# A change to a kernel

A Trainium2 kernel in raw Bass. Each change is traced through the code before it is run; then its result is given, and at the end why.

## The inputs

The reference program's inputs, by name, type and shape:

~~~text
r_dense_features: float32 [2048, 128]
ids: int32 [2048, 26]
tbl_0: float32 [1250, 128]
tbl_1: float32 [12500, 128]
tbl_2: float32 [1250, 128]
tbl_3: float32 [1250, 128]
tbl_4: float32 [125000, 128]
tbl_5: float32 [1250, 128]
tbl_6: float32 [1000, 128]
tbl_7: float32 [1000, 128]
tbl_8: float32 [1250, 128]
tbl_9: float32 [1000, 128]
tbl_10: float32 [12500, 128]
tbl_11: float32 [12500, 128]
tbl_12: float32 [1000, 128]
tbl_13: float32 [1250, 128]
tbl_14: float32 [1000, 128]
tbl_15: float32 [1000, 128]
tbl_16: float32 [1250, 128]
tbl_17: float32 [1000, 128]
tbl_18: float32 [1000, 128]
tbl_19: float32 [1250, 128]
tbl_20: float32 [1000, 128]
tbl_21: float32 [1000, 128]
tbl_22: float32 [12500, 128]
tbl_23: float32 [1250, 128]
tbl_24: float32 [12500, 128]
tbl_25: float32 [12500, 128]
W_top1: float32 [479, 512]
b_top1: float32 [512]
W_top2: float32 [512, 256]
b_top2: float32 [256]
W_top3: float32 [256, 1]
~~~

## The kernel

This version passes the check below. Lines that stand in the diff are not repeated here, as marked.

~~~python
import concourse.bass as bass
from concourse import mybir
from contextlib import ExitStack
BATCH = 2048
DIM = 128
TABLE_ROWS = [1250, 12500, 1250, 1250, 125000, 1250, 1000, 1000, 1250, 1000, 12500, 12500, 1000,
              1250, 1000, 1000, 1250, 1000, 1000, 1250, 1000, 1000, 12500, 1250, 12500, 12500]
N_TABLES = len(TABLE_ROWS)
FEATURES = N_TABLES + 1
HIDDEN1 = 512
HIDDEN2 = 256
TILE = 128
N_TILES = BATCH // TILE
# ... lines 14 to 20 stand in the diff
N_GATHERED = len(GATHERED_TABLES)
TABLE_ORDER = GATHERED_TABLES + ONEHOT_TABLES
SPLIT = N_GATHERED + 1
# ... lines 24 to 34 stand in the diff
CHUNK = 8
CHUNKS = GMM // CHUNK
PAIR_G = FEATURES - 1
PAIRS = FEATURES * (FEATURES - 1) // 2
PAIR_KT = -(-PAIRS // 128)
# ... lines 40 to 45 stand in the diff
        g = f
        while g < PAIR_G:
            n = min(PAIR_G - g, 128 - row % 128)
            moves.append((f, g, n, row // 128, row % 128))
            g += n
            row += n
    return moves
MOVES = pair_moves()
def w1_rows():
    place = [0] + [f + 1 for f in TABLE_ORDER]
    start = [f * (2 * FEATURES - f - 1) // 2 for f in range(FEATURES)]
    rows = []
    for i in range(FEATURES):
# ... lines 59 to 66 stand in the diff
    ALU = mybir.AluOpType
    ACT = mybir.ActivationFunctionType
    dense_v = dense.rearrange("(p t) d -> p t d", t=N_TILES)
    ids_v = ids.rearrange("(p t) f -> p (t f)", t=N_TILES)
    out_v = out.rearrange("(p t) o -> p (t o)", t=N_TILES)
    ctx = ExitStack()
    with ctx:
        def sb(name, shape, dt=fp32):
            return ctx.enter_context(nc.sbuf_tensor(name, shape, dt))
        def pb(name, shape):
            return ctx.enter_context(nc.psum_tensor(name, shape, fp32))
        def sem(name):
            return ctx.enter_context(nc.semaphore(name))
        ids_all = sb("ids_all", [128, N_TILES * N_TABLES], i32)
        ids_tile = sb("ids_tile", [128, SLOTS, N_GATHERED], i32)
        ids_cast = sb("ids_cast", [128, SLOTS, N_ONEHOT], fp32r)
# ... lines 83 to 103 stand in the diff
        ident = sb("ident", [128, 128])
        ident_r = sb("ident_r", [128, 128], fp32r)
        ps_t = [pb(f"ps_t{i}", [128, PER_BANK * TILE]) for i in range(2)]
        ps_g = [pb(f"ps_g{i}", [128, CHUNK, 128]) for i in range(2)]
        ps_m = [pb(f"ps_m{i}", [128, 512]) for i in range(2)]
        ids_loaded = sem("ids_loaded")
        ids_copied = sem("ids_copied")
        pool_passed = sem("pool_passed")
# ... lines 112 to 182 stand in the diff
        @block.gpsimd
        def _(pool):
            pool.memset(ident[:, :], 0.0).then_inc(ident_ready, 1)
            pool.wait_ge(ident_ready, 1)
            pool.affine_select(out=ident[:, :], in_=ident[:, :], compare_op=ALU.not_equal, fill=1.0,
                               base=0, pattern=[[-1, 128]], channel_multiplier=1).then_inc(ident_ready, 1)
            pool.iota(row_id_int[:, :], pattern=[[1, OH_ROWS]], base=0, channel_multiplier=OH_ROWS).then_inc(row_ids_made, 1)
            def gather(q, b, first=False):
                t = SLOTS * q + b
                if not first:
                    pool.wait_ge(transposed, T_BATCHES * (t - SLOTS + 1))
                    pool.sem_inc(pool_passed)
                pool.tensor_copy(ids_tile[:, b, :], ids_all[:, bass.ds(t * N_TABLES, N_GATHERED)]).then_inc(ids_copied, 1)
                pool.wait_ge(ids_copied, t + 1)
                pool.sem_inc(pool_passed)
                for f in range(N_GATHERED):
                    pool.indirect_dma_start(
                        out=emb[:, b, f, :], out_offset=None, in_=tables[GATHERED_TABLES[f]][:, :],
                        in_offset=bass.IndirectOffsetOnAxis(ap=ids_tile[:, b, f:f + 1], axis=0),
                    ).then_inc(gathered[b], 16)
            pool.wait_ge(ids_loaded, 16)
            for b in range(SLOTS):
                gather(0, b, first=True)
            with pool.Fori(1, GROUPS) as q:
                for b in range(SLOTS):
                    gather(q, b)
        @block.tensor
        def _(pe):
            def spread_ids(i):
                for b in range(SLOTS):
                    last = nc.tensor.matmul(ps_m[i % 2][:, b * TILE:(b + 1) * TILE],
                                            ids_cast[:, b, i:i + 1].to_broadcast([128, 128]), ident_r[:, :],
                                            start=True, stop=True)
                last.then_inc(ids_spread, 1)
            def spread_first_ids(q):
# ... lines 218 to 232 stand in the diff
                                ps_t[j % 2][:, k * GCOLS:(k + 1) * GCOLS], part[:, i, r * DIM:(r + 1) * DIM],
                                onehot[0:OH_PARTS, i % 2, r, :], start=(r == 0 and part is table_high),
                                stop=(r == OH_ROWS - 1 and part is table_low))
                    last.then_inc(onehot_used, 1)
                    if i + 2 < N_ONEHOT:
                        spread_ids(i + 2)
            def transposes(q, b):
                pe.wait_ge(gathered[b], 16 * N_GATHERED * (q + 1))
# ... lines 241 to 315 stand in the diff
                src = ids_all[:, bass.ds(q * SLOTS * N_TABLES, SLOTS * N_TABLES)].rearrange("p (b f) -> p b f", b=SLOTS)
# ... lines 317 to 428 stand in the diff
        a = inputs[name]
        if name == "ids":
            a = a[:, TABLE_ORDER]
        if name == "W_top1":
            a = a[w1_rows()]
        a = _np.ascontiguousarray(a)
# ... lines 435 to 441 stand in the diff
~~~

## The check

Each version is built for the chip and then run in the instruction-level simulator with its race detector on. The run must end, and the outputs must be finite and agree with the reference within bounds. A version can fail by a data race, a semaphore race, a deadlock, NaN or inf, wrong values, a read of memory that it has not written, or a refusal by the build. The simulator fills memory that was never written with NaN and refuses most reads of bytes that still belong to an earlier tile. The race detector takes semaphore waits and drains, with what follows from them, as order. Queue order serves between TensorE's matmuls and transposes, except in the row-tile case below; on another engine it does not order a compute instruction's write after an earlier compute instruction's read, whatever the distance. It also counts as data races, when nothing orders them, two engines on one PSUM bank and 32-partition quadrant, reads included; two matmuls from different row tiles of one tiling mode into one bank and quadrant; and two Pool instructions in which different Q7 cores both read or both write the same 16 partitions, the cores being counted from each operand's start partition. A wait on an engine's compute instruction covers its earlier compute instructions. Most reads of SBUF or PSUM bytes last written under another tensor's name are refused, padding included.

## Change 1, to the kernel above

~~~diff
--- before.py
+++ after.py
@@ -14,7 +14,7 @@
 SLOTS = 2
 GROUPS = N_TILES // SLOTS
 GCOLS = SLOTS * TILE
-N_ONEHOT = 8
+N_ONEHOT = 7
 SMALL = min(TABLE_ROWS)
 ONEHOT_TABLES = [f for f in range(N_TABLES) if TABLE_ROWS[f] == SMALL][:N_ONEHOT]
 GATHERED_TABLES = [f for f in range(N_TABLES) if f not in ONEHOT_TABLES]
@@ -24,11 +24,11 @@
 OH_ROWS = 8
 OH_PARTS = SMALL // OH_ROWS
 OH_PER_BANK = 512 // GCOLS
-OH_BANKS = N_ONEHOT // OH_PER_BANK
-STAGES = 6
+OH_BANKS = -(-N_ONEHOT // OH_PER_BANK)
 PER_BANK = 512 // TILE
 T_BATCHES = -(-SPLIT // PER_BANK)
 T_USES = OH_BANKS + SLOTS * T_BATCHES
+assert T_USES % 2 == 0
 ROWS = 32
 PACK = 128 // ROWS
 GMM = TILE // PACK
@@ -40,6 +40,10 @@
 KT1 = PAIR_KT + 1
 M1 = HIDDEN1 // 128
 M2 = HIDDEN2 // 128
+UNIT = OH_ROWS * DIM
+W1_UNITS = KT1 * HIDDEN1 // UNIT
+UNITS = N_ONEHOT + W1_UNITS + M1 * HIDDEN2 // UNIT
+STAGES = PAIR_G * GCOLS // UNIT
 def pair_moves():
     moves, row = [], 0
     for f in range(FEATURES - 1):
@@ -59,8 +63,11 @@
         for j in range(i + 1, FEATURES):
             f, g = sorted((place[i], place[j]))
             rows.append(start[f] + g - f - 1)
-    return rows + list(range(PAIRS, PAIRS + DIM))
-def build(nc, dense, ids, tables, w1, b1, w2, b2, w3, out):
+    unused = [0] * (PAIR_KT * 128 - PAIRS)
+    return rows + unused + list(range(PAIRS, PAIRS + DIM))
+def copies_before(n, bank):
+    return (n + 1 - bank) // 2
+def build(nc, dense, dense_t, ids, tables, w1, b1, w2, b2, w3, out):
     fp32 = mybir.dt.float32
     fp32r = mybir.dt.float32r
     i32 = mybir.dt.int32
@@ -83,21 +90,26 @@
         emb = sb("emb", [128, SLOTS, N_GATHERED, DIM])
         dns = sb("dns", [128, SLOTS, DIM])
         featT = sb("featT", [128, SLOTS, TILE, ROWS])
-        denseT = sb("denseT", [128, BATCH])
         gram_all = sb("gram", [128, PAIR_G * GCOLS])
         gram = gram_all[0:PAIR_G, :].rearrange("f (g n) -> f g n", g=PAIR_G)
-        stage = gram_all[0:OH_PARTS, 0:STAGES * OH_ROWS * DIM].rearrange("p (i n) -> p i n", i=STAGES)
+        stage = gram_all[:, 0:STAGES * UNIT].rearrange("p (i n) -> p i n", i=STAGES)
         table_high = sb("table_high", [OH_PARTS, N_ONEHOT, OH_ROWS * DIM], fp32r)
         table_low = sb("table_low", [OH_PARTS, N_ONEHOT, OH_ROWS * DIM], fp32r)
         row_id_int = sb("row_id_int", [128, OH_ROWS], i32)
         row_id = sb("row_id", [128, OH_ROWS])
         onehot = sb("onehot", [128, 2, OH_ROWS, GCOLS], fp32r)
-        pairsT = sb("pairsT", [128, PAIR_KT, GCOLS])
-        h1 = sb("h1", [128, M1, GCOLS])
+        x1 = sb("x1", [128, KT1, GCOLS])
+        x1_high = sb("x1_high", [128, KT1, GCOLS], fp32r)
+        x1_low = sb("x1_low", [128, KT1, GCOLS], fp32r)
+        h1 = sb("h1", [128, 2, GCOLS])
+        h1_high = sb("h1_high", [128, M1, GCOLS], fp32r)
+        h1_low = sb("h1_low", [128, M1, GCOLS], fp32r)
         h2 = sb("h2", [128, M2, GCOLS])
         y = sb("y", [128, N_TILES])
-        w1_sb = sb("w1_sb", [128, KT1, HIDDEN1])
-        w2_sb = sb("w2_sb", [128, M1, HIDDEN2])
+        w1_high = sb("w1_high", [128, KT1, HIDDEN1], fp32r)
+        w1_low = sb("w1_low", [128, KT1, HIDDEN1], fp32r)
+        w2_high = sb("w2_high", [128, M1, HIDDEN2], fp32r)
+        w2_low = sb("w2_low", [128, M1, HIDDEN2], fp32r)
         w3_sb = sb("w3_sb", [128, M2])
         b1_sb = sb("b1_sb", [128, M1])
         b2_sb = sb("b2_sb", [128, M2])
@@ -112,71 +124,94 @@
         sp_passed = sem("sp_passed")
         gathered = [sem(f"gathered{b}") for b in range(SLOTS)]
         dense_loaded = [sem(f"dense_loaded{b}") for b in range(SLOTS)]
-        weights_loaded = sem("weights_loaded")
         biases_loaded = sem("biases_loaded")
         ident_ready = sem("ident_ready")
         pads_zeroed = sem("pads_zeroed")
         row_ids_made = sem("row_ids_made")
         setup_done = sem("setup_done")
-        stage_loaded = [sem(f"stage_loaded{i}") for i in range(N_ONEHOT)]
-        high_made = sem("high_made")
-        low_made = sem("low_made")
+        unit_loaded = [sem(f"unit_loaded{i}") for i in range(UNITS)]
+        unit_high = sem("unit_high")
+        unit_low = sem("unit_low")
         ids_casted = sem("ids_casted")
         ids_spread = sem("ids_spread")
         onehot_made = sem("onehot_made")
         onehot_used = sem("onehot_used")
         transposed = sem("transposed")
-        feat_copied = sem("feat_copied")
+        bank_copied = [sem(f"bank_copied{i}") for i in range(2)]
         gram_made = sem("gram_made")
         gram_copied = sem("gram_copied")
         pairs_packed = sem("pairs_packed")
+        dense_packed = sem("dense_packed")
+        x1_high_made = sem("x1_high_made")
+        x1_low_made = sem("x1_low_made")
         h1_made = sem("h1_made")
         h1_copied = sem("h1_copied")
+        h1_low_made = sem("h1_low_made")
         h2_made = sem("h2_made")
         h2_copied = sem("h2_copied")
         y_made = sem("y_made")
         y_copied = sem("y_copied")
         out_stored = sem("out_stored")
+        def features(f, n):
+            return featT[:, :, :, f:f + n].rearrange("d b s f -> d f b s")
+        def transposed_batch(b, i):
+            n = OH_BANKS + b * T_BATCHES + i
+            k = min(PER_BANK, SPLIT - i * PER_BANK)
+            src = ps_t[n % 2][:, 0:k * TILE].rearrange("d (f s) -> d f s", f=k)
+            return n, src, features(i * PER_BANK, k)[:, :, b, :]
+        x1_tiles = [(128, 0, PAIR_KT - 1), (PAIRS - (PAIR_KT - 1) * 128, PAIR_KT - 1, PAIR_KT), (128, PAIR_KT, KT1)]
+        w1_half = KT1 // W1_UNITS
+        def unit(u):
+            if u < N_ONEHOT:
+                src = tables[ONEHOT_TABLES[u]].rearrange("(p k) d -> p k d", k=OH_ROWS)
+                return src, table_high[:, u, :], table_low[:, u, :]
+            if u < N_ONEHOT + W1_UNITS:
+                k = (u - N_ONEHOT) * w1_half
+                src = w1.rearrange("(k p) n -> p k n", p=128)[:, k:k + w1_half, :]
+                return src, w1_high[:, k:k + w1_half, :], w1_low[:, k:k + w1_half, :]
+            return w2.rearrange("(k p) n -> p k n", p=128), w2_high[:, :, :], w2_low[:, :, :]
+        def staged(u, like):
+            room = stage[0:like.shape[0], u % STAGES, :]
+            return room if len(like.shape) == 2 else room.rearrange("p (k n) -> p k n", k=like.shape[1])
         block = ctx.enter_context(nc.Block())
         @block.sync
         def _(sp):
             def load_dense(t, b):
                 sp.dma_start(dns[:, b, :], dense_v[:, bass.ds(t, 1), :]).then_inc(dense_loaded[b], 16)
-            def pack_pairs(q, first=False):
+            def pack_x1(q, first=False):
+                if not first:
+                    sp.wait_ge(x1_high_made, q)
+                    sp.sem_inc(sp_passed)
+                    sp.wait_ge(x1_low_made, q)
+                    sp.sem_inc(sp_passed)
+                sp.dma_start(x1[:, PAIR_KT, :], dense_t[:, bass.ds(q * GCOLS, GCOLS)]).then_inc(dense_packed, 16)
                 sp.wait_ge(gram_copied, SLOTS * CHUNKS * (q + 1))
                 sp.sem_inc(sp_passed)
-                if not first:
-                    sp.wait_ge(h1_made, M1 * q)
-                    sp.sem_inc(sp_passed)
                 for f, g, n, kt, row in MOVES:
-                    sp.dma_start(pairsT[row:row + n, kt, :], gram[f:f + 1, g:g + n, :]).then_inc(pairs_packed, 16)
+                    sp.dma_start(x1[row:row + n, kt, :], gram[f:f + 1, g:g + n, :]).then_inc(pairs_packed, 16)
             def next_dense(q):
                 for b in range(SLOTS):
                     sp.wait_ge(transposed, T_BATCHES * (SLOTS * q + b + 1))
                     sp.sem_inc(sp_passed)
                     load_dense(SLOTS * (q + 1) + b, b)
-            def load_table(i):
-                sp.dma_start(stage[:, i % STAGES, :], tables[ONEHOT_TABLES[i]].rearrange(
-                    "(p k) d -> p (k d)", k=OH_ROWS)).then_inc(stage_loaded[i], 16)
+            def load_unit(u):
+                src, high, _ = unit(u)
+                sp.dma_start(staged(u, src), src).then_inc(unit_loaded[u], 16)
             sp.dma_start(ids_all[:, :], ids_v).then_inc(ids_loaded, 16)
             for b in range(SLOTS):
                 load_dense(b, b)
-            for i in range(N_ONEHOT):
-                if i >= STAGES:
-                    sp.wait_ge(high_made, i - STAGES + 1)
-                    sp.wait_ge(low_made, i - STAGES + 1)
-                load_table(i)
-            for kt in range(PAIR_KT):
-                n = min(128, PAIRS - kt * 128)
-                sp.dma_start(w1_sb[0:n, kt, :], w1[kt * 128:kt * 128 + n, :]).then_inc(weights_loaded, 16)
-            sp.dma_start(w1_sb[:, PAIR_KT, :], w1[PAIRS:PAIRS + DIM, :]).then_inc(weights_loaded, 16)
-            sp.dma_start(w2_sb[:, :, :], w2.rearrange("(k p) n -> p k n", p=128)).then_inc(weights_loaded, 16)
+            for u in range(UNITS):
+                if u >= STAGES:
+                    sp.wait_ge(unit_high, u - STAGES + 1)
+                    sp.wait_ge(unit_low, u - STAGES + 1)
+                load_unit(u)
             next_dense(0)
-            pack_pairs(0, first=True)
+            sp.wait_ge(setup_done, 4)
+            pack_x1(0, first=True)
             with sp.Fori(1, GROUPS - 1) as q:
                 next_dense(q)
-                pack_pairs(q)
-            pack_pairs(GROUPS - 1)
+                pack_x1(q)
+            pack_x1(GROUPS - 1)
             sp.wait_ge(y_copied, GROUPS)
             sp.dma_start(out_v, y[:, :]).then_inc(out_stored, 16)
             sp.wait_ge(out_stored, 16)
@@ -218,15 +253,17 @@
                 pe.wait_ge(ids_casted, q + 1)
                 for i in range(2):
                     spread_ids(i)
+            def bank_free(q, n):
+                pe.wait_ge(bank_copied[n % 2], T_USES // 2 * q + n // 2)
             def onehot_products(q, first=False):
                 for i in range(N_ONEHOT):
                     j, k = i // OH_PER_BANK, i % OH_PER_BANK
                     pe.wait_ge(onehot_made, N_ONEHOT * q + i + 1)
                     if first:
-                        pe.wait_ge(high_made, i + 1)
-                        pe.wait_ge(low_made, i + 1)
+                        pe.wait_ge(unit_high, i + 1)
+                        pe.wait_ge(unit_low, i + 1)
                     if k == 0 and not (first and j < 2):
-                        pe.wait_ge(feat_copied, T_USES * q + j - 1)
+                        bank_free(q, j)
                     for r in range(OH_ROWS):
                         for part in (table_high, table_low):
                             last = nc.tensor.matmul(
@@ -241,75 +278,107 @@
                 pe.wait_ge(dense_loaded[b], 16 * (q + 1))
                 for i in range(T_BATCHES):
                     n = OH_BANKS + b * T_BATCHES + i
-                    pe.wait_ge(feat_copied, T_USES * q + n - 1)
+                    bank_free(q, n)
                     for k in range(min(PER_BANK, SPLIT - i * PER_BANK)):
                         f = i * PER_BANK + k
                         src = dns[:, b, :] if f == 0 else emb[:, b, f - 1, :]
                         last = nc.tensor.transpose(ps_t[n % 2][:, k * TILE:(k + 1) * TILE], src, ident[:, :])
                     last.then_inc(transposed, 1)
-            def gram_products(q, b, first=False):
-                pe.wait_ge(feat_copied, T_USES * q + OH_BANKS + T_BATCHES * (b + 1))
-                for c in range(CHUNKS):
-                    n = b * CHUNKS + c
-                    if not (first and n < 2):
-                        pe.wait_ge(gram_copied, SLOTS * CHUNKS * q + n - 1)
-                    for k in range(CHUNK):
-                        s = (c * CHUNK + k) * PACK
-                        last = nc.tensor.matmul(ps_g[n % 2][:, k, 0:PACK * PAIR_G], featT[:, b, s:s + PACK, :],
-                                                featT[:, b, s:s + PACK, 1:FEATURES], start=True, stop=True)
-                    last.then_inc(gram_made, 1)
+            def features_ready(q, b):
+                for bank in range(2):
+                    n = copies_before(OH_BANKS + T_BATCHES * (b + 1), bank)
+                    pe.wait_ge(bank_copied[bank], T_USES // 2 * q + n)
+            def gram_chunk(q, b, c, first=False):
+                n = b * CHUNKS + c
+                if not (first and n < 2):
+                    pe.wait_ge(gram_copied, SLOTS * CHUNKS * q + n - 1)
+                for k in range(CHUNK):
+                    s = (c * CHUNK + k) * PACK
+                    last = nc.tensor.matmul(ps_g[n % 2][:, k, 0:PACK * PAIR_G], featT[:, b, s:s + PACK, :],
+                                            featT[:, b, s:s + PACK, 1:FEATURES], start=True, stop=True)
+                last.then_inc(gram_made, 1)
+            def split_products(out, w_high, w_low, x_high, x_low, first, final):
+                nc.tensor.matmul(out, w_high, x_high, start=first, stop=False)
+                nc.tensor.matmul(out, w_high, x_low, start=False, stop=False)
+                return nc.tensor.matmul(out, w_low, x_high, start=False, stop=final)
             def layer1(q):
-                pe.wait_ge(pairs_packed, 16 * len(MOVES) * (q + 1))
+                pe.wait_ge(x1_high_made, q + 1)
+                pe.wait_ge(x1_low_made, q + 1)
                 for m in range(M1):
                     if m >= 2:
                         pe.wait_ge(h1_copied, M1 * q + m - 1)
                     for kt in range(KT1):
                         n = min(128, PAIRS - kt * 128) if kt < PAIR_KT else 128
-                        rhs = pairsT[0:n, kt, :] if kt < PAIR_KT else denseT[:, bass.ds(q * GCOLS, GCOLS)]
-                        last = nc.tensor.matmul(ps_m[m % 2][:, 0:GCOLS], w1_sb[0:n, kt, m * 128:(m + 1) * 128], rhs,
-                                                start=(kt == 0), stop=(kt == KT1 - 1))
+                        cols = slice(m * 128, (m + 1) * 128)
+                        last = split_products(ps_m[m % 2][:, 0:GCOLS], w1_high[0:n, kt, cols], w1_low[0:n, kt, cols],
+                                              x1_high[0:n, kt, :], x1_low[0:n, kt, :], kt == 0, kt == KT1 - 1)
                     last.then_inc(h1_made, 1)
-            def layers23(q):
+            def layer2(q):
+                pe.wait_ge(h1_copied, M1 * (q + 1))
+                pe.wait_ge(h1_low_made, M1 * (q + 1))
                 for m in range(M2):
-                    pe.wait_ge(h1_copied, M1 * (q + 1))
                     for kt in range(M1):
-                        last = nc.tensor.matmul(ps_m[m % 2][:, 0:GCOLS], w2_sb[:, kt, m * 128:(m + 1) * 128],
-                                                h1[:, kt, :], start=(kt == 0), stop=(kt == M1 - 1))
+                        cols = slice(m * 128, (m + 1) * 128)
+                        last = split_products(ps_m[m % 2][:, 0:GCOLS], w2_high[:, kt, cols], w2_low[:, kt, cols],
+                                              h1_high[:, kt, :], h1_low[:, kt, :], kt == 0, kt == M1 - 1)
                     last.then_inc(h2_made, 1)
+            def layer3(q):
                 pe.wait_ge(h2_copied, M2 * (q + 1))
                 for b in range(SLOTS):
                     for kt in range(M2):
-                        last = nc.tensor.matmul(ps_m[0][:, b:b + 1], h2[:, kt, b * TILE:(b + 1) * TILE],
+                        last = nc.tensor.matmul(ps_t[0][:, b:b + 1], h2[:, kt, b * TILE:(b + 1) * TILE],
                                                 w3_sb[:, kt:kt + 1], start=(kt == 0), stop=(kt == M2 - 1))
                 last.then_inc(y_made, 1)
-                pe.wait_ge(y_copied, q + 1)
+            pe.wait_ge(ident_ready, 2)
             pe.wait_ge(setup_done, 3)
             spread_first_ids(0)
             onehot_products(0, first=True)
             transposes(0, 0)
-            gram_products(0, 0, first=True)
+            features_ready(0, 0)
+            for c in range(CHUNKS):
+                gram_chunk(0, 0, c, first=True)
+            transposes(0, 1)
+            features_ready(0, 1)
+            gram_chunk(0, 1, 0)
             spread_first_ids(1)
-            transposes(0, 1)
-            gram_products(0, 1)
-            pe.wait_ge(weights_loaded, 16 * (KT1 + 1))
+            for c in range(1, CHUNKS):
+                gram_chunk(0, 1, c)
+            pe.wait_ge(unit_high, UNITS)
+            pe.wait_ge(unit_low, UNITS)
             with pe.Fori(1, GROUPS - 1) as q:
                 onehot_products(q)
                 transposes(q, 0)
-                gram_products(q, 0)
+                features_ready(q, 0)
+                for c in range(CHUNKS):
+                    gram_chunk(q, 0, c)
                 layer1(q - 1)
-                layers23(q - 1)
+                transposes(q, 1)
+                layer2(q - 1)
+                features_ready(q, 1)
+                gram_chunk(q, 1, 0)
+                layer3(q - 1)
                 spread_first_ids(q + 1)
-                transposes(q, 1)
-                gram_products(q, 1)
-            onehot_products(GROUPS - 1)
-            transposes(GROUPS - 1, 0)
-            gram_products(GROUPS - 1, 0)
-            layer1(GROUPS - 2)
-            layers23(GROUPS - 2)
-            transposes(GROUPS - 1, 1)
-            gram_products(GROUPS - 1, 1)
-            layer1(GROUPS - 1)
-            layers23(GROUPS - 1)
+                for c in range(1, CHUNKS):
+                    gram_chunk(q, 1, c)
+                pe.wait_ge(y_copied, q)
+            q = GROUPS - 1
+            onehot_products(q)
+            transposes(q, 0)
+            features_ready(q, 0)
+            for c in range(CHUNKS):
+                gram_chunk(q, 0, c)
+            layer1(q - 1)
+            transposes(q, 1)
+            layer2(q - 1)
+            features_ready(q, 1)
+            gram_chunk(q, 1, 0)
+            layer3(q - 1)
+            for c in range(1, CHUNKS):
+                gram_chunk(q, 1, c)
+            layer1(q)
+            layer2(q)
+            pe.wait_ge(y_copied, q)
+            layer3(q)
         @block.vector
         def _(dve):
             def cast_ids(q):
@@ -317,112 +386,160 @@
                 nc.vector.tensor_copy(ids_cast[:, :, :], src[:, :, N_GATHERED:N_TABLES]).then_inc(ids_casted, 1)
             def make_onehot(q, i):
                 dve.wait_ge(ids_spread, N_ONEHOT * q + i + 1)
-                if not (isinstance(q, int) and q == 0 and i < 2):
+                if i >= 2:
                     dve.wait_ge(onehot_used, N_ONEHOT * q + i - 1)
+                elif not (isinstance(q, int) and q == 0):
+                    dve.wait_ge(onehot_used, N_ONEHOT * (q - 1) + (N_ONEHOT - 1 - i) // 2 * 2 + i + 1)
                 nc.vector.tensor_tensor(
                     onehot[:, i % 2, :, :], ps_m[i % 2][:, 0:GCOLS].unsqueeze(1).to_broadcast([128, OH_ROWS, GCOLS]),
                     row_id[:, :].unsqueeze(2).to_broadcast([128, OH_ROWS, GCOLS]), ALU.is_equal).then_inc(onehot_made, 1)
-            def features(f, n):
-                return featT[:, :, :, f:f + n].rearrange("d b s f -> d f b s")
-            def copy_products(q, first=False):
-                if not first:
-                    dve.wait_ge(gram_made, SLOTS * CHUNKS * q)
-                for j in range(OH_BANKS):
-                    for i in range(OH_PER_BANK * j + 2, min(OH_PER_BANK * (j + 1) + 2, N_ONEHOT)):
-                        make_onehot(q, i)
-                    dve.wait_ge(onehot_used, N_ONEHOT * q + OH_PER_BANK * (j + 1))
-                    nc.vector.tensor_copy(
-                        features(SPLIT + OH_PER_BANK * j, OH_PER_BANK),
-                        ps_t[j % 2][:, :].rearrange("d (f b s) -> d f b s", f=OH_PER_BANK, b=SLOTS)).then_inc(feat_copied, 1)
-            def copy_transposes(q, b):
+            def copy_transposes(q, b, i):
+                n, src, dst = transposed_batch(b, i)
+                if n % 2 == 0:
+                    dve.wait_ge(transposed, SLOTS * T_BATCHES * q + b * T_BATCHES + i + 1)
+                    nc.vector.tensor_copy(dst, src).then_inc(bank_copied[0], 1)
+            def split_x1(q):
+                dve.wait_ge(x1_high_made, q + 1)
+                for p, k0, k1 in x1_tiles:
+                    last = nc.vector.tensor_sub(x1_low[0:p, k0:k1, :], x1[0:p, k0:k1, :],
+                                                x1_high[0:p, k0:k1, :].bitcast(fp32))
+                last.then_inc(x1_low_made, 1)
+            def split_h1(q, m):
+                dve.wait_ge(h1_copied, M1 * q + m + 1)
+                nc.vector.tensor_sub(h1_low[:, m, :], h1[:, m % 2, :],
+                                     h1_high[:, m, :].bitcast(fp32)).then_inc(h1_low_made, 1)
+            def group(q, mlp=True, following=True):
+                for i in range(2, N_ONEHOT):
+                    make_onehot(q, i)
+                if following:
+                    cast_ids(q + 1)
                 for i in range(T_BATCHES):
-                    n = OH_BANKS + b * T_BATCHES + i
-                    dve.wait_ge(transposed, SLOTS * T_BATCHES * q + b * T_BATCHES + i + 1)
-                    k = min(PER_BANK, SPLIT - i * PER_BANK)
-                    src = ps_t[n % 2][:, 0:k * TILE].rearrange("d (f s) -> d f s", f=k)
-                    if i == 0:
-                        nc.vector.tensor_copy(denseT[:, bass.ds(q * GCOLS + b * TILE, TILE)], src[:, 0, :])
-                    nc.vector.tensor_copy(features(i * PER_BANK, k)[:, :, b, :], src).then_inc(feat_copied, 1)
-            def first_onehots(q):
-                cast_ids(q)
-                for i in range(2):
-                    make_onehot(q, i)
+                    copy_transposes(q, 0, i)
+                if mlp:
+                    split_x1(q - 1)
+                    for m in range(M1 - 1):
+                        split_h1(q - 1, m)
+                for i in range(T_BATCHES):
+                    copy_transposes(q, 1, i)
+                    if i == 1 and mlp:
+                        split_h1(q - 1, M1 - 1)
+                if following:
+                    for i in range(2):
+                        make_onehot(q + 1, i)
             nc.vector.memset(featT[:, :, :, FEATURES:ROWS], 0.0).then_inc(setup_done, 1)
             dve.wait_ge(row_ids_made, 1)
             nc.vector.tensor_copy(row_id[:, :], row_id_int[:, :]).then_inc(setup_done, 1)
             dve.wait_ge(ident_ready, 2)
             nc.vector.tensor_copy(ident_r[:, :], ident[:, :]).then_inc(setup_done, 1)
+            nc.vector.memset(x1[:, PAIR_KT - 1, :], 0.0).then_inc(setup_done, 1)
             dve.wait_ge(ids_loaded, 16)
-            dve.wait_ge(setup_done, 3)
-            first_onehots(0)
-            for i in range(N_ONEHOT):
-                dve.wait_ge(high_made, i + 1)
-                nc.vector.tensor_sub(table_low[:, i, :], stage[:, i % STAGES, :],
-                                     table_high[:, i, :].bitcast(fp32)).then_inc(low_made, 1)
-            copy_products(0, first=True)
-            copy_transposes(0, 0)
-            first_onehots(1)
-            copy_transposes(0, 1)
+            dve.wait_ge(setup_done, 4)
+            cast_ids(0)
+            for i in range(2):
+                make_onehot(0, i)
+            for u in range(UNITS):
+                dve.wait_ge(unit_high, u + 1)
+                _, high, low = unit(u)
+                nc.vector.tensor_sub(low, staged(u, low), high.bitcast(fp32)).then_inc(unit_low, 1)
+            group(0, mlp=False)
             with dve.Fori(1, GROUPS - 1) as q:
-                copy_products(q)
-                copy_transposes(q, 0)
-                first_onehots(q + 1)
-                copy_transposes(q, 1)
-            copy_products(GROUPS - 1)
-            copy_transposes(GROUPS - 1, 0)
-            copy_transposes(GROUPS - 1, 1)
+                group(q)
+            group(GROUPS - 1, following=False)
+            split_x1(GROUPS - 1)
+            for m in range(M1):
+                split_h1(GROUPS - 1, m)
         @block.scalar
         def _(act):
             with nc.allow_non_contiguous_dma(reason="768 bias values, once"):
                 act.dma_start(b1_sb[:, :], b1.rearrange("(m p) -> p m", p=128)).then_inc(biases_loaded, 16)
                 act.dma_start(b2_sb[:, :], b2.rearrange("(m p) -> p m", p=128)).then_inc(biases_loaded, 16)
                 act.dma_start(w3_sb[:, :], w3.rearrange("(m p) o -> p (m o)", p=128)).then_inc(biases_loaded, 16)
-            for i in range(N_ONEHOT):
-                act.wait_ge(stage_loaded[i], 16)
-                nc.scalar.activation(table_high[:, i, :], stage[:, i % STAGES, :], ACT.Copy).then_inc(high_made, 1)
-            def copy_gram(q, b, first=False):
-                if b == 0 and not first:
-                    act.wait_ge(pairs_packed, 16 * len(MOVES) * q)
-                for c in range(CHUNKS):
-                    n = b * CHUNKS + c
-                    act.wait_ge(gram_made, SLOTS * CHUNKS * q + n + 1)
-                    cols = gram[:, :, b * TILE + c * CHUNK * PACK:b * TILE + (c + 1) * CHUNK * PACK]
-                    cols = cols.rearrange("f g (k s) -> f s k g", s=PACK)
-                    for s in range(PACK):
-                        last = nc.scalar.activation(
-                            cols[:, s, :, :], ps_g[n % 2][s * ROWS:s * ROWS + PAIR_G, :, s * PAIR_G:(s + 1) * PAIR_G],
-                            ACT.Copy)
-                    last.then_inc(gram_copied, 1)
-            def relu1(q):
+            for u in range(UNITS):
+                act.wait_ge(unit_loaded[u], 16)
+                _, high, _ = unit(u)
+                nc.scalar.activation(high, staged(u, high), ACT.Copy).then_inc(unit_high, 1)
+            def copy_products(q):
+                for j in range(OH_BANKS):
+                    k = min(OH_PER_BANK, N_ONEHOT - OH_PER_BANK * j)
+                    act.wait_ge(onehot_used, N_ONEHOT * q + OH_PER_BANK * j + k)
+                    nc.scalar.activation(
+                        features(SPLIT + OH_PER_BANK * j, k),
+                        ps_t[j % 2][:, 0:k * GCOLS].rearrange("d (f b s) -> d f b s", f=k, b=SLOTS),
+                        ACT.Copy).then_inc(bank_copied[j % 2], 1)
+            def copy_transposes(q, b):
+                for i in range(T_BATCHES):
+                    n, src, dst = transposed_batch(b, i)
+                    if n % 2 == 1:
+                        act.wait_ge(transposed, SLOTS * T_BATCHES * q + b * T_BATCHES + i + 1)
+                        nc.scalar.activation(dst, src, ACT.Copy).then_inc(bank_copied[1], 1)
+            def copy_gram(q, b, c):
+                n = b * CHUNKS + c
+                act.wait_ge(gram_made, SLOTS * CHUNKS * q + n + 1)
+                cols = gram[:, :, b * TILE + c * CHUNK * PACK:b * TILE + (c + 1) * CHUNK * PACK]
+                cols = cols.rearrange("f g (k s) -> f s k g", s=PACK)
+                for s in range(PACK):
+                    last = nc.scalar.activation(
+                        cols[:, s, :, :], ps_g[n % 2][s * ROWS:s * ROWS + PAIR_G, :, s * PAIR_G:(s + 1) * PAIR_G],
+                        ACT.Copy)
+                last.then_inc(gram_copied, 1)
+            def split_x1(q):
+                act.wait_ge(dense_packed, 16 * (q + 1))
+                act.wait_ge(pairs_packed, 16 * len(MOVES) * (q + 1))
+                for p, k0, k1 in x1_tiles:
+                    last = nc.scalar.activation(x1_high[0:p, k0:k1, :], x1[0:p, k0:k1, :], ACT.Copy)
+                last.then_inc(x1_high_made, 1)
+            def relu1(q, first=False):
                 for m in range(M1):
                     act.wait_ge(h1_made, M1 * q + m + 1)
-                    nc.scalar.activation(h1[:, m, :], ps_m[m % 2][:, 0:GCOLS], ACT.Relu,
+                    if not (first and m < 2):
+                        act.wait_ge(h1_low_made, M1 * q + m - 1)
+                    nc.scalar.activation(h1[:, m % 2, :], ps_m[m % 2][:, 0:GCOLS], ACT.Relu, bias=b1_sb[:, m:m + 1])
+                    nc.scalar.activation(h1_high[:, m, :], ps_m[m % 2][:, 0:GCOLS], ACT.Relu,
                                          bias=b1_sb[:, m:m + 1]).then_inc(h1_copied, 1)
             def relu2(q):
                 for m in range(M2):
                     act.wait_ge(h2_made, M2 * q + m + 1)
                     nc.scalar.activation(h2[:, m, :], ps_m[m % 2][:, 0:GCOLS], ACT.Relu,
                                          bias=b2_sb[:, m:m + 1]).then_inc(h2_copied, 1)
+            def copy_scores(q):
                 act.wait_ge(y_made, q + 1)
-                nc.scalar.activation(y[:, bass.ds(q * SLOTS, SLOTS)], ps_m[0][:, 0:SLOTS], ACT.Copy).then_inc(y_copied, 1)
-            act.wait_ge(low_made, N_ONEHOT)
-            for b in range(SLOTS):
-                copy_gram(0, b, first=True)
+                nc.scalar.activation(y[:, bass.ds(q * SLOTS, SLOTS)], ps_t[0][:, 0:SLOTS], ACT.Copy).then_inc(y_copied, 1)
+            def group(q, mlp=True, first_mlp=False):
+                copy_products(q)
+                copy_transposes(q, 0)
+                for c in range(CHUNKS):
+                    if mlp and c == CHUNKS // 2:
+                        split_x1(q - 1)
+                    copy_gram(q, 0, c)
+                if mlp:
+                    relu1(q - 1, first=first_mlp)
+                copy_transposes(q, 1)
+                if mlp:
+                    relu2(q - 1)
+                copy_gram(q, 1, 0)
+                if mlp:
+                    copy_scores(q - 1)
+                for c in range(1, CHUNKS):
+                    copy_gram(q, 1, c)
+            act.wait_ge(unit_low, UNITS)
+            group(0, mlp=False)
             act.wait_ge(biases_loaded, 48)
-            with act.Fori(1, GROUPS) as q:
-                copy_gram(q, 0)
-                relu1(q - 1)
-                relu2(q - 1)
-                copy_gram(q, 1)
+            group(1, first_mlp=True)
+            with act.Fori(2, GROUPS) as q:
+                group(q)
+            split_x1(GROUPS - 1)
             relu1(GROUPS - 1)
             relu2(GROUPS - 1)
+            copy_scores(GROUPS - 1)
 def kernel(**inputs):
     import numpy as _np
     import concourse.bacc as _bacc
     from concourse import mybir as _mybir
     from concourse.bass_utils import run_bass_kernel_spmd as _run
     nc = _bacc.Bacc("TRN2", target_bir_lowering=False, num_devices=1)
-    names = ["r_dense_features", "ids"] + [f"tbl_{f}" for f in range(N_TABLES)]
+    by_tile = _np.asarray(inputs["r_dense_features"]).reshape(TILE, N_TILES, DIM).transpose(2, 1, 0)
+    inputs["dense_t"] = by_tile.reshape(DIM, BATCH)
+    names = ["r_dense_features", "dense_t", "ids"] + [f"tbl_{f}" for f in range(N_TABLES)]
     names += ["W_top1", "b_top1", "W_top2", "b_top2", "W_top3"]
     arrays, args = {}, {}
     for name in names:
@@ -435,7 +552,7 @@
         arrays[f"in_{name}_dram"] = a
         args[name] = nc.dram_tensor(f"in_{name}_dram", a.shape, _mybir.dt.from_np(a.dtype), kind="ExternalInput").ap()
     out = nc.dram_tensor("out_0_dram", (BATCH, 1), _mybir.dt.float32, kind="ExternalOutput").ap()
-    build(nc, args["r_dense_features"], args["ids"], [args[f"tbl_{f}"] for f in range(N_TABLES)], args["W_top1"],
+    build(nc, args["r_dense_features"], args["dense_t"], args["ids"], [args[f"tbl_{f}"] for f in range(N_TABLES)], args["W_top1"],
           args["b_top1"], args["W_top2"], args["b_top2"], args["W_top3"], out)
     r = _run(nc, [arrays], core_ids=[0])
     return r.results[0]["out_0_dram"]
~~~

### Trace

1. The diff, hunk by hunk.
 - `N_ONEHOT` goes from 8 to 7. `OH_BANKS` is rounded up, and `UNIT`, `W1_UNITS`, `UNITS` and a derived `STAGES` are added.
 - `w1_rows` pads the weights; `dense_t` is a new input.
 - `denseT`, `pairsT`, `w1_sb` and `w2_sb` give way to `x1`, `h1` and weight high/low pairs; `stage` uses 128 partitions of `gram_all`.
 - Semaphores: `unit_*`, `bank_copied[2]`, `dense_packed`, `x1_*_made` and `h1_low_made` replace the old ones.
 - SP: `pack_x1` and `load_unit`. PE: `bank_free`, `features_ready`, `gram_chunk`, split layers, and scores in `ps_t[0]`.
 - DVE: even-bank copies and low parts. ACT: one-hot copies, odd-bank copies, high parts, and a new order around `copy_gram`.

2. Constants: 26 tables and 27 features give `N_GATHERED` 19, `SPLIT` 20, `T_BATCHES` 5, `OH_PER_BANK` 2, `OH_BANKS` 4 and `T_USES` 14, which is even. `PAIRS` is 351, `PAIR_KT` 3, `KT1` 4, `M1` 4, `M2` 2. `UNIT` is 1024, `W1_UNITS` 2, `UNITS` 7+2+1 = 10, `STAGES` 6656//1024 = 6. `GMM` is 32, so `CHUNKS` is 4. Padded `w1` has 351+33+128 = 512 rows, as `(k p)` needs.

3. Does SBUF still fit? The large terms in bytes: ids 1872, `emb` 19456, `dns` 1024, `featT` 32768, `gram_all` 26624, tables 57344, `onehot` 16384, three x1 buffers 12288, three h1 buffers 10240, `h2` 2048, w1 16384, w2 8192, identities 1024, small ones about 160. The total is about 205,800, against roughly 212,992 usable by the Trainium skill's SBUF page. It fits. PSUM is 2+4+2 = 8 banks.

4. Is a stage slot refilled early, or does `gram` overwrite it? Unit 6 reuses slot 0 after `unit_high` ≥ 1 and `unit_low` ≥ 1, so both readers are done. Before the first gram copy stands `act.wait_ge(unit_low, UNITS)`; each low part follows its high part. Closed.

5. Can `bank_copied[0]`, incremented by ACT and DVE, be met by the wrong increment? The uses of bank 0 are n = 0, 2 (ACT), then 4, 6, 8, 10, 12 (DVE). For n=4, `bank_free` waits 7q+2, and DVE cannot copy n=4 until PE has transposed it. Each use waits for its predecessor, so one increment at a time is open. `features_ready` asks 5 and 4 after nine copies, 7 and 7 after fourteen, which matches.

6. With an odd count, is `onehot` rewritten under a reader? For the next group, i=0 waits 7(q-1)+7, the use of i=6; i=1 waits 7(q-1)+6, the use of i=5. Both are the last readers of their slots. `cast_ids(q + 1)` follows `make_onehot(q,6)`, which waited for spread 7q+7, so `ids_cast` is free.

7. `ps_m` and `ps_t[0]`: layer 1 starts after all seven `onehot_made`; m=2 waits `h1_copied` 4q+1. Layer 2 waits for all four copies, and `layer3` waits for both h2 copies before the next spread. `layer3` writes `ps_t[0]` after `features_ready(q, 1)`, and the next group's use follows `pe.wait_ge(y_copied, q)`. Closed.

8. `featT` lost its DVE wait on `gram_made`. ACT's `copy_products(q)` follows its own `copy_gram(q-1,1,3)`, which waited for `gram_made` 8q. DVE's copies wait for a `transposed` that PE issues after the gram products of q-1, and that wait covers the earlier PE work. Closed.

9. `x1` and `h1`: `pack_x1(q)` waits `x1_high_made` q and `x1_low_made` q before rewriting, and the first pack follows `setup_done` 4. `relu1` for m waits `h1_low_made` 4q+m-1, the last reader of slot m%2. Row tile 2 is read only in rows 0 to 95, exclusive, which the moves fill.

10. `gram` lost a wait. The removed ACT lines are `if b == 0 and not first:` and `act.wait_ge(pairs_packed, 16 * len(MOVES) * q)`, ahead of the first chunk. The reader is SP's `sp.dma_start(x1[row:row + n, kt, :], gram[f:f + 1, g:g + n, :])`, which takes all 256 columns of each pair. Is there still an order between those reads for group q-1 and the writes of group q?

11. Group 1 on ACT runs `copy_products(1)`, `copy_transposes(1, 0)`, then the loop: `if mlp and c == CHUNKS // 2: split_x1(q - 1)`. With `CHUNKS` 4 this holds at c=2. So `copy_gram(1,0,0)` writes columns 0 to 31 and `copy_gram(1,0,1)` columns 32 to 63 before ACT reaches `pairs_packed` ≥ 16·len(MOVES). The moves of group 0 are issued after `gram_copied` ≥ 8, the end of group 0's copies; only their start is ordered.

12. Does another engine carry the order? `copy_gram(1,0,0)` waits `gram_made` 9, from PE's `gram_chunk(1,0,0)`. PE before that point waits `bank_copied`, `onehot_made`, `gathered`, `dense_loaded` and `gram_copied` 7. Group 1's `dense_loaded` comes from `next_dense(0)`, issued before `pack_x1(0)`. PE's `x1_high_made` wait stands in `layer1(0)`, after the four chunks. DVE reaches `split_x1(0)` only after its b=0 copies, and it is itself waiting for ACT's c=2. Pool waits only for `transposed`. ACT's `biases_loaded` concerns other DMAs. No path leads from `pairs_packed` to chunks 0 and 1.

13. A middle trip, q=4: `copy_gram(4,0,0)` needs `gram_made` 33, while the moves of group 3 are covered only by `pairs_packed` 16·len(MOVES)·4 at c=2. The last trip, q=7, is the same. `split_x1(7)` after the loop has no later gram write. Chunks 2 and 3 and all of b=1 are covered, so the exposure is 64 of 256 columns in groups 1 to 7.

14. Could a cycle stop the run sooner? SP's `pack_x1(q-1)` needs only group q-1's gram copies and earlier splits. ACT at c=2 then proceeds, DVE splits, PE runs `layer1`, and `relu1` gets its low parts from DVE in turn. DVE's last `split_h1` sits after n=10, whose predecessors are ready. No cycle appears.

15. Weighing: space, counters, PSUM reuse and start-up close. The gram write of chunks 0 and 1 against the still unfinished pack DMAs has no semaphore between them, whatever the timing. The Trainium skill's DMA page puts completion only in the full semaphore increment, so issue on SP gives none. The forecast is a data race on `gram` between ACT and the pack DMAs, first in group 1.

Verdict before the run: it fails with a data race (chance of passing: 4 in 100).

### Result

The version failed with a data race.

~~~text
RaceCondition: Single-core race (core 0)
WRITE(gram) without proper synchronization with prior op READ(gram) that updates pairs_packed to 16, but this WRITE only waited on pairs_packed >= 0. The prior op is SDMA packets on HWDGE queue of SP (qSPDynamicHW) engines 0,1,2,3,4,5,6,7,8,9,10,11,12 (#16 on engine 0).
Prior Instruction I-83 :  SP DMACopy out=[dt.float32@x1_set:[[1024, 26], [1, 1], [1, 256]]] in=[dt.float32@gram_set:[[6656, 1], [256, 26], [1, 256]]] queue=qSPDynamicHW mode=Copy oob_is_err=True cce_op=AluOpType.bypass single_packet=False ant_dge_precooked=False  update:S[pairs_packed]+=16
Current Instruction I-1964 : ACT Activation wait:S[gram_made]>=9 out=[dt.float32@gram_set:[[6656, 26], [4, 8], [256, 26]]] in=[dt.float32@ps_g0_set:[[1024, 26], [128, 8], [1, 26]], 0, 1, 0] func=ActivationFunctionType.Copy 
~~~

## Trying a fix

Steps 10 to 12 found it: I-83 is SP's pack DMA still reading `gram`, and I-1964, waiting `gram_made` ≥ 9, is `copy_gram(1,0,0)`, with `pairs_packed` counted only as ≥ 0. The removed full-count wait must return before chunk 0; there it covers chunk 1 too, and `split_x1` can stay.

~~~diff
--- before.py
+++ after.py
@@ -509,4 +509,6 @@
                 copy_transposes(q, 0)
                 for c in range(CHUNKS):
+                    if mlp and c == 0:
+                        act.wait_ge(pairs_packed, 16 * len(MOVES) * q)
                     if mlp and c == CHUNKS // 2:
                         split_x1(q - 1)
~~~

Before ACT writes `gram` in group q, `pairs_packed` now covers every pack DMA through group q-1. Those DMAs need only that group's `gram_copied` and earlier splits, so the earlier wait closes no cycle. The next increments follow ACT's later copies, so the wait is not raced. Group 0 skips it, and `split_x1` repeats the same count. The main risk is a second fault hidden so far in the reworked bank counters or split buffers; none appears in the recount. Chance of passing: 88 in 100.

The patched version passed the check.

The run confirms that the restored full-count wait removes the reported race with no new fault; the patched version was not run on a chip. The patch cures the fault and keeps `split_x1` in place. It gives up copying chunks 0 and 1 during the pack DMAs. "must return" is too strong: an equal wait through `split_x1` at c = 0 also serves. "need only" omits `next_dense`'s `transposed` waits and, for group 0, SP's start-up waits on `unit_high`, `unit_low` and `setup_done`; all are met before ACT reaches the new wait. No other place needs mending.

## Why change 1 failed

The deciding rule comes from the Trainium skill's DMA page: only the full semaphore increment says that a DMA is done. Before the change, `act.wait_ge(pairs_packed, 16 * len(MOVES) * q)` stood ahead of the first chunk and held back every gram write of the group. A chip could pack the new group's values into `x1` and give wrong scores; not run.

The trace in hindsight. The forecast was right, by the true cause. Steps 10 to 12 decided it: the removed wait, the c = 2 placement, and no other path from `pairs_packed` to chunk 0.

Step 12 is false in "Pool waits only for `transposed`". Its gather also waits for `ids_copied`, and its start-up for `ident_ready` and `ids_loaded`. None of these waits, up to group 1's chunk 0, follows the completion of group 0's pack DMAs, so the finding stands.

Step 14 is false in "needs only group q-1's gram copies and earlier splits". SP also stands behind `next_dense`'s `transposed` waits and, for group 0, its start-up waits. All of them are met without ACT's c = 2, so no cycle follows.

The patched version's pass supports, within this check, the closures on space, counters, PSUM reuse and deadlock. Groups 2 to 7 follow from the code; the message shows group 1 only. No second fault was named.

To carry over. When a wait that protects a buffer from being overwritten is removed, or is left to one that comes later, check every write that now comes before it: each needs some other order after the outstanding reads of the bytes it writes.
